# A change to a kernel

A Trainium2 kernel in raw Bass. Each change is traced through the code before it is run; then its result is given, and at the end why.

## The reference

~~~python
import numpy as np
import jax
import jax.numpy as jnp
def _softmax(x, axis=-1):
    return jax.nn.softmax(x, axis=axis)
def _gelu(x):
    return jax.nn.gelu(x, approximate=True)
def _silu(x):
    return jax.nn.silu(x)
def _sigmoid(x):
    return jax.nn.sigmoid(x)
def _layernorm(x, axis=-1, eps=1e-05):
    m = jnp.mean(x, axis=axis, keepdims=True)
    v = jnp.var(x, axis=axis, keepdims=True)
    return (x - m) / jnp.sqrt(v + eps)
def _scatter_add(tgt, idx, src, axis=0):
    return tgt.at[idx].add(src)
def _segment_sum(src, seg, n):
    return jax.ops.segment_sum(src, seg, n)
kernel_name = 'mk_rec_standalone_d1_rec_r8_b88c2e'
def setup_inputs(seed: int=0):
    np.random.seed(seed)
    _w = jnp.asarray
    def _rec_inputs():
        import jax
        import jax.numpy as jnp
        _rk = jax.random.key(seed)
        r_user = jax.random.randint(jax.random.fold_in(_rk, 1), (2048, 1), 16, 49993, jnp.int32)
        r_item = jnp.stack([jax.random.randint(jax.random.fold_in(jax.random.fold_in(_rk, 2), 0), (2048,), 1, 1000, jnp.int32), jax.random.randint(jax.random.fold_in(jax.random.fold_in(_rk, 2), 1), (2048,), 1, 1000, jnp.int32), jax.random.randint(jax.random.fold_in(jax.random.fold_in(_rk, 2), 2), (2048,), 0, 1000, jnp.int32)], axis=1)
        r_rec_his = jax.random.randint(jax.random.fold_in(_rk, 3), (2048, 200, 3), 0, 1000, jnp.int32)
        return (r_user, r_item, r_rec_his)
    r_user, r_item, r_rec_his = _rec_inputs()
    def _L0_rec_setup():
        import jax, jax.numpy as jnp
        import numpy as np
        B, L = (256, 200)
        D_FEAT = 32
        E = 3 * D_FEAT
        U = 64
        HID_ATT = 36
        H1, H2 = (200, 80)
        V_USER, V_ITEM = (6250, 1000)
        EPS = 1e-08
        def _dice(x, alpha, gamma, beta):
            mean = jnp.mean(x, axis=0, keepdims=True)
            var = jnp.var(x, axis=0, ddof=1, keepdims=True)
            xn = (x - mean) / jnp.sqrt(var + EPS) * gamma + beta
            p = jax.nn.sigmoid(xn)
            return alpha * (1.0 - p) * xn + p * xn
        key = jax.random.key(seed)
        ks = jax.random.split(key, 24)
        f = jax.random.normal
        inp = {'user': jax.random.randint(ks[0], (B, 1), 0, V_USER), 'item': jax.random.randint(ks[1], (B, 3), 0, V_ITEM), 'rec_his': jax.random.randint(ks[2], (B, L, 3), 0, V_ITEM), 'table_user': f(ks[3], (V_USER, U), dtype=jnp.float32) * 0.05, 'table_i1': f(ks[4], (V_ITEM, D_FEAT), dtype=jnp.float32) * 0.05, 'table_i2': f(ks[5], (V_ITEM, D_FEAT), dtype=jnp.float32) * 0.05, 'table_i3': f(ks[6], (V_ITEM, D_FEAT), dtype=jnp.float32) * 0.05, 'w_att1': f(ks[7], (HID_ATT, 4 * E), dtype=jnp.float32) * 0.05, 'b_att1': jnp.zeros((HID_ATT,), jnp.float32), 'w_att2': f(ks[8], (1, HID_ATT), dtype=jnp.float32) * 0.05, 'b_att2': jnp.zeros((1,), jnp.float32), 'w1': f(ks[9], (H1, 2 * E + U), dtype=jnp.float32) * 0.05, 'b1': jnp.zeros((H1,), jnp.float32), 'a1': f(ks[10], (H1,), dtype=jnp.float32) * 0.05, 'g1': jnp.ones((H1,), jnp.float32), 'be1': jnp.zeros((H1,), jnp.float32), 'w2': f(ks[11], (H2, H1), dtype=jnp.float32) * 0.05, 'b2': jnp.zeros((H2,), jnp.float32), 'a2': f(ks[12], (H2,), dtype=jnp.float32) * 0.05, 'g2': jnp.ones((H2,), jnp.float32), 'be2': jnp.zeros((H2,), jnp.float32), 'w3': f(ks[13], (1, H2), dtype=jnp.float32) * 0.05, 'b3': jnp.zeros((1,), jnp.float32)}
        return inp
    _L0_rec_all = _L0_rec_setup()
    _L0_rec_in = {k: v for k, v in _L0_rec_all.items() if k in ('table_user', 'table_i1', 'table_i2', 'table_i3', 'w_att1', 'b_att1', 'w_att2', 'b_att2', 'w1', 'b1', 'a1', 'g1', 'be1', 'w2', 'b2', 'a2', 'g2', 'be2', 'w3', 'b3')}
    del _L0_rec_all
    return {'r_user': r_user, 'r_item': r_item, 'r_rec_his': r_rec_his, 'L0_rec_table_user': _L0_rec_in['table_user'], 'L0_rec_table_i1': _L0_rec_in['table_i1'], 'L0_rec_table_i2': _L0_rec_in['table_i2'], 'L0_rec_table_i3': _L0_rec_in['table_i3'], 'L0_rec_w_att1': _L0_rec_in['w_att1'], 'L0_rec_b_att1': _L0_rec_in['b_att1'], 'L0_rec_w_att2': _L0_rec_in['w_att2'], 'L0_rec_b_att2': _L0_rec_in['b_att2'], 'L0_rec_w1': _L0_rec_in['w1'], 'L0_rec_b1': _L0_rec_in['b1'], 'L0_rec_a1': _L0_rec_in['a1'], 'L0_rec_g1': _L0_rec_in['g1'], 'L0_rec_be1': _L0_rec_in['be1'], 'L0_rec_w2': _L0_rec_in['w2'], 'L0_rec_b2': _L0_rec_in['b2'], 'L0_rec_a2': _L0_rec_in['a2'], 'L0_rec_g2': _L0_rec_in['g2'], 'L0_rec_be2': _L0_rec_in['be2'], 'L0_rec_w3': _L0_rec_in['w3'], 'L0_rec_b3': _L0_rec_in['b3']}
def reference(r_user, r_item, r_rec_his, L0_rec_table_user, L0_rec_table_i1, L0_rec_table_i2, L0_rec_table_i3, L0_rec_w_att1, L0_rec_b_att1, L0_rec_w_att2, L0_rec_b_att2, L0_rec_w1, L0_rec_b1, L0_rec_a1, L0_rec_g1, L0_rec_be1, L0_rec_w2, L0_rec_b2, L0_rec_a2, L0_rec_g2, L0_rec_be2, L0_rec_w3, L0_rec_b3):
    import jax
    import jax.numpy as jnp
    def _L0_rec_ref(user, item, rec_his, table_user, table_i1, table_i2, table_i3, w_att1, b_att1, w_att2, b_att2, w1, b1, a1, g1, be1, w2, b2, a2, g2, be2, w3, b3):
        import jax, jax.numpy as jnp
        import numpy as np
        B, L = (256, 200)
        D_FEAT = 32
        E = 3 * D_FEAT
        U = 64
        HID_ATT = 36
        H1, H2 = (200, 80)
        V_USER, V_ITEM = (6250, 1000)
        EPS = 1e-08
        def _dice(x, alpha, gamma, beta):
            mean = jnp.mean(x, axis=0, keepdims=True)
            var = jnp.var(x, axis=0, ddof=1, keepdims=True)
            xn = (x - mean) / jnp.sqrt(var + EPS) * gamma + beta
            p = jax.nn.sigmoid(xn)
            return alpha * (1.0 - p) * xn + p * xn
        user_emb = table_user[user[:, 0]]
        item_emb = jnp.concatenate([table_i1[item[:, 0]], table_i2[item[:, 1]], table_i3[item[:, 2]]], axis=1)
        ub = jnp.concatenate([table_i1[rec_his[:, :, 0]], table_i2[rec_his[:, :, 1]], table_i3[rec_his[:, :, 2]]], axis=2)
        mask = rec_his[:, :, 0] == 0
        q = jnp.broadcast_to(item_emb[:, None, :], ub.shape)
        att_in = jnp.concatenate([q, ub, q - ub, q * ub], axis=-1)
        h = att_in @ w_att1.T + b_att1
        score = (h @ w_att2.T + b_att2)[..., 0]
        score = jnp.where(mask, 0.0, score)
        browse = jnp.einsum('bl,ble->be', score, ub)
        feat = jnp.concatenate([item_emb, browse, user_emb], axis=-1)
        x = _dice(feat @ w1.T + b1, a1, g1, be1)
        x = _dice(x @ w2.T + b2, a2, g2, be2)
        x = jax.nn.sigmoid(x @ w3.T + b3)
        return x[:, 0]
    y = _L0_rec_ref(r_user, r_item, r_rec_his, L0_rec_table_user, L0_rec_table_i1, L0_rec_table_i2, L0_rec_table_i3, L0_rec_w_att1, L0_rec_b_att1, L0_rec_w_att2, L0_rec_b_att2, L0_rec_w1, L0_rec_b1, L0_rec_a1, L0_rec_g1, L0_rec_be1, L0_rec_w2, L0_rec_b2, L0_rec_a2, L0_rec_g2, L0_rec_be2, L0_rec_w3, L0_rec_b3)
    return y
_drawn_inputs = setup_inputs
def setup_inputs(seed=0):
    import zlib
    import numpy as np
    out = dict(_drawn_inputs(seed))
    spreads = {'L0_rec_b_att1': (0.0, 0.322),
     'L0_rec_b1': (0.0, 0.8),
     'L0_rec_g1': (1.0, 0.2),
     'L0_rec_be1': (0.0, 0.751),
     'L0_rec_b2': (0.0, 0.8),
     'L0_rec_g2': (1.0, 0.6),
     'L0_rec_be2': (0.0, 0.787)}
    factors = {'L0_rec_a1': 7.103, 'L0_rec_a2': 8.0}
    for name, (base, spread) in spreads.items():
        noise = np.random.default_rng([zlib.crc32(name.encode()), seed]).standard_normal(out[name].shape)
        drawn = base * np.exp(spread * noise) if base else spread * noise
        out[name] = jnp.asarray(drawn.astype(out[name].dtype))
    for name, factor in factors.items():
        out[name] = (out[name] * factor).astype(out[name].dtype)
    return out
~~~

## The kernel

This version passes the check below. Parts that the changes do not touch are left out, as marked.

~~~python
from contextlib import ExitStack
import concourse.bass as bass
from concourse import mybir
F32 = mybir.dt.float32
BF16 = mybir.dt.bfloat16
I32 = mybir.dt.int32
U32 = mybir.dt.uint32
ALU = mybir.AluOpType
ACT = mybir.ActivationFunctionType
AX = mybir.AxisListType
FEAT = (1, 2, 0)
def build(nc, r_user, r_item, r_his, table_user, table_i1, table_i2, table_i3, w_att1, b_att1,
          w_att2, b_att2, w1, b1, a1, g1, be1, w2, b2, a2, g2, be2, w3, b3, out):
    B, HIST, NF = r_his.shape
    V, D = table_i1.shape
    VU, DU = table_user.shape
    HID = w_att1.shape[0]
    H1, H2 = w1.shape[0], w2.shape[0]
    tables = (table_i1, table_i2, table_i3)
    E = NF * D
# ... lines 21 to 37 stand in the diff
        def pb(name, shape, dt=F32):
            return ctx.enter_context(nc.psum_tensor(name, shape, dt))
        def sem(name):
            return ctx.enter_context(nc.semaphore(name))
        scoretab = sb("scoretab", [128, 2, HALF // 4, 3, U, 4], BF16)
        scores_f = sb("scores_f", [HJ, HALF // 4, LO, 4])
        scores_b = sb("scores_b", [HJ, HALF // 4, 3, LO, 4], BF16)
# ... lines 45 to 59 stand in the diff
        digit_f = raw[:, :].bitcast(F32)
        digits_b = sb("digits_b", [HALF, 2, HIST * NF], BF16)
        iota_i = sb("iota_i", [POS, HI, 4], I32)
        iota_hi = sb("iota_hi", [POS, HI, 4], BF16)
        iota_lo = sb("iota_lo", [POS, LO, 4], BF16)
        identf = sb("identf", [128, 128])
        identb = sb("identb", [128, 128], BF16)
        table_blk = sb("table_blk", [HJ, LO, NF, D])
        tableT = sb("tableT", [E + 1, LO, HJ])
# ... lines 69 to 89 left out
        w1T = sb("w1T", [E, 3, 2, MH])
        w2_rows = weights_flat[0:H2, 1024:1024 + H1]
        w2T = sb("w2T", [MH, 2, H2])
# ... lines 93 to 107 left out
        sel = pb("sel", [128, 4, 512])
        hiT_ps = pb("hiT_ps", [128, 2, 1024], BF16)
        wsum_ps = pb("wsum_ps", [128, 512])
        misc = pb("misc", [128, 512])
        misc_b = misc[:, :].bitcast(BF16)
        weights_in = sem("weights_in")
        tables_in = sem("tables_in")
# ... lines 115 to 120 left out
        blk_zero = sem("blk_zero")
        const_ready = sem("const_ready")
# ... lines 123 to 127 left out
        raw_f_ready = sem("raw_f_ready")
        digit_step = sem("digit_step")
        digits_b_ready = sem("digits_b_ready")
        keep_ready = sem("keep_ready")
        hi_ready = sem("hi_ready")
        lo_ready = sem("lo_ready")
# ... lines 134 to 140 stand in the diff
        scaled_ready = sem("scaled_ready")
        wsum_full = sem("wsum_full")
        wsum_copied = sem("wsum_copied")
        scoretab_zero = sem("scoretab_zero")
        scores_split = sem("scores_split")
# ... lines 146 to 157 left out
        pool_passed = sem("pool_passed")
        pe_passed = sem("pe_passed")
# ... lines 160 to 179 stand in the diff
        FIRST = 7
        SC_LAG = 3
# ... lines 182 to 184 left out
        def _(sp):
            def await_ge(signal, value):
                sp.wait_ge(signal, value)
                if not isinstance(value, int):
                    sp.sem_inc(sp_passed, 1)
# ... lines 190 to 193 left out
            for j in range(NF):
                sp.dma_start(wa[:, :, j, :], wsrc[:, :, FEAT[j], :]).then_inc(weights_in, 16)
            sp.wait_ge(attw_ready, 1)
            sp.dma_start(w2col[0:HID, E:E + 1], w_att2.rearrange("o h -> h o")).then_inc(weights_in, 16)
            sp.dma_start(wd[0:HID, E:E + 1], b_att1.rearrange("(h o) -> h o", o=1)).then_inc(weights_in, 16)
            sp.dma_start(wd[HID:HID + 1, E:E + 1], b_att2.rearrange("(h o) -> h o", o=1)).then_inc(weights_in, 16)
# ... lines 200 to 221 stand in the diff
            def collect_sums(t, w):
                k = 4 * t + w
                await_ge(wsum_copied, 8 * k + 8)
                if not (isinstance(k, int) and k < 1):
                    await_ge(weightsum_in, NF * 16 * k)
# ... lines 227 to 233 stand in the diff
            def tile(t, last=False):
                load_rows(2 * t + 1)
                if not (isinstance(t, int) and t == 0):
# ... lines 237 to 255 left out
        def _(pool):
            n_step = [0]
            def await_ge(signal, value):
                pool.wait_ge(signal, value)
                if not isinstance(value, int):
                    pool.sem_inc(pool_passed, 1)
            def chain(ins):
                n_step[0] += 1
                ins.then_inc(pool_step, 1)
# ... lines 265 to 287 stand in the diff
                await_ge(ids_ready, 1 if isinstance(t, int) else 2 * t)
                for j in range(NF):
# ... lines 290 to 299 left out
            def split(t, n):
                k = t * STEPS + n
                hb, q0, p2 = n // 8, (n % 8) * 4, n % 2
                if n in (0, 8):
                    await_ge(keep_ready, (2 * t + hb + 1) * 2)
# ... lines 305 to 323 stand in the diff
                await_ge(scores_step, 2 * k + 1)
                pool.tensor_tensor(full, full, part[0], ALU.subtract).then_inc(scores_step, 1)
                await_ge(scores_step, 2 * k + 2)
# ... lines 327 to 335 stand in the diff
                    make_digits(2 * t + 1)
                if n == 3 and not last:
                    await_ge(misc_full, item_read(t))
                    gather_items(t + 1)
                if n == 4:
                    if not (isinstance(t, int) and t == 0):
                        await_ge(misc_full, misc_before(t, 4) + 1)
# ... lines 343 to 354 left out
            def item_read(t):
                return ITEM0 if isinstance(t, int) and t == 0 else misc_before(t - 1, 16) + 1
            chain(pool.memset(identf[:, :], 0.0))
# ... lines 358 to 367 stand in the diff
                src = item_ids[:, :, FEAT[c]] if c < NF else user_ids[:, :]
                if c == NF:
                    await_ge(user_ids_in, 16)
                chain(pool.tensor_copy(ids_raw[:, :], src))
                chain(pool.tensor_scalar(ids_neg[:, :], ids_raw[:, :], 0.0, float(rows), ALU.is_lt, ALU.mult))
                chain(pool.tensor_tensor(ids_f[:, :], ids_raw[:, :], ids_neg[:, :], ALU.add))
                chain(pool.tensor_scalar(ids_u[:, :, c], ids_f[:, :], 0.0, float(rows - 1), ALU.max, ALU.min))
            make_digits(0)
# ... lines 376 to 383 stand in the diff
                for n in range(2, STEPS + 2):
                    step(t + n // STEPS, n % STEPS)
            for n in range(2, STEPS):
                step(TILES - 1, n, last=True)
        @block.tensor
        def _(pe):
            def await_ge(signal, value):
                pe.wait_ge(signal, value)
                if not isinstance(value, int):
                    pe.sem_inc(pe_passed, 1)
            def hi_columns(s4, q, c):
                return onehot_hi[:, s4, q * HJ * 4 + c:q * HJ * 4 + c + 127 * 4 + 1:4]
# ... lines 396 to 401 stand in the diff
                    q = (s % 2) * 2 + c // 4
                    mm = pe.transpose(hiT_ps[:, s % 2, c * POS:(c + 1) * POS], hi_columns((s // 2) % 4, q, c % 4),
                                      identb[0:POS, 0:POS])
                mm.then_inc(hiT_full, 1)
            def read_scores(t, s):
                k = t * SLOTS + s
                pe.wait_ge(hiT_copied, k + 1)
# ... lines 409 to 421 stand in the diff
                n = s // 2
                pe.wait_ge(scaled_ready, t * STEPS + n + 1)
                if not (isinstance(k, int) and k < 1):
# ... lines 425 to 432 left out
            def task(what, seq, t):
# ... lines 434 to 436 left out
                if name == "attw":
                    await_ge(attw_ready, 3)
                    pe.matmul(misc[0:E, 0:1], wa[:, 0, :, :].rearrange("p j e -> p (j e)"), w2col[0:HID, E:E + 1],
                              start=True, stop=True)
                    pe.matmul(misc[0:E, 1:2], wa[:, 3, :, :].rearrange("p j e -> p (j e)"), w2col[0:HID, E:E + 1],
# ... lines 442 to 449 stand in the diff
                elif name == "w1T":
                    await_ge(small_in, 16 * N_SMALL)
# ... lines 452 to 473 left out
                elif name == "item":
                    await_ge(item_rows_in, (t + 1) * (NF * 16))
                    mm = pe.transpose(misc[0:E, 0:TILE], item_rows[:, :, :].rearrange("p j e -> p (j e)"),
                                      identf[:, :])
                elif name == "query":
                    if isinstance(t, int) and t == 0:
                        await_ge(mapq_ready, 1)
# ... lines 481 to 488 stand in the diff
                    for lo in range(LO):
                        mm = pe.matmul(misc[0:E, 0:TILE].rearrange("p (w b) -> p w b", w=4),
                                       table_blk[:, lo, :, :].rearrange("p j e -> p (j e)"),
                                       weightsum[0:HJ, :, lo, :], start=(lo == 0), stop=(lo == LO - 1))
                elif name == "userT":
                    await_ge(user_rows_in, (t + 1) * 16)
# ... lines 495 to 503 left out
            def slot(t, s, last=False):
# ... lines 505 to 518 left out
                if s >= SC_LAG:
                    add_scores(t, s - SC_LAG)
# ... lines 521 to 526 stand in the diff
            for s in range(FIRST):
                slot(0, s)
# ... lines 529 to 550 left out
        def _(act):
# ... lines 552 to 587 left out
            def task(what, seq, t):
                act.wait_ge(misc_full, seq + 1)
                name = what if isinstance(what, str) else what[0]
                if name == "attw":
                    act.activation(vcol[:, :], misc[0:E, 0:2], ACT.Copy).then_inc(vcol_ready, 1)
                    act.activation(mapq[0:E, E:E + 1], misc[0:E, 0:1], ACT.Copy)
# ... lines 594 to 601 stand in the diff
                    ins = act.activation(w1T[0:DU, 2, :, :].rearrange("p m h -> p (m h)"), misc[0:DU, 0:2 * MH], ACT.Copy)
                elif name == "w2T":
                    ins = act.activation(w2T[:, :, :].rearrange("p m h -> p (m h)"), misc[0:MH, 0:2 * H2], ACT.Copy)
                elif name == "digit":
                    kind, hb = what[1], what[2]
                    for j in range(NF):
                        ins = act.activation(
# ... lines 609 to 614 stand in the diff
                        act.wait_ge(item_kept, t)
                    ins = act.activation(item_now[0:E, :], misc[0:E, 0:TILE], ACT.Copy)
                elif name == "query":
                    ins = act.activation(queryT[:, :], misc[0:E + 1, 0:TILE], ACT.Copy)
                elif name == "scoretab":
# ... lines 620 to 629 stand in the diff
                    ins = act.activation(userT[:, :], misc[0:DU, 0:TILE], ACT.Copy)
                elif name == "layer1":
                    for m in range(2):
# ... lines 633 to 639 stand in the diff
                    copy_hiT(t + 1, 0)
                if s in in_slot:
                    what = in_slot[s]
# ... lines 643 to 651 left out
                elif not (isinstance(t, int) and t == 0):
                    copy_sums(t - 1, s - SC_LAG + SLOTS)
            act.wait_ge(blk_zero, 2)
# ... lines 655 to 660 stand in the diff
            with act.Fori(0, TILES - 1) as t:
                for s in range(FIRST, SLOTS + FIRST):
# ... lines 663 to 692 left out
            for q in range(4):
                act.wait_ge(head_full, 4 + q + 1)
                act.activation(probs[:, q * 512:(q + 1) * 512], sel[0:1, q, :], ACT.Sigmoid,
# ... lines 696 to 704 stand in the diff
                    elif n == 0:
# ... lines 706 to 760 stand in the diff
            dve.memset(item_now[E:E + 1, :], 1.0)
            dve.wait_ge(dve_tail_pre, 5)
            dve.memset(tableT[E:E + 1, :, (NF - 1) * HI:NF * HI], 1.0).then_inc(blk_zero, 1)
            dve.wait_ge(weights_in, (NF + 3) * 16)
            flat = [wa[:, a, :, :].rearrange("p j e -> p (j e)") for a in range(4)]
            dve.tensor_tensor(wd[0:HID, 0:E], flat[1], flat[2], ALU.subtract).then_inc(attw_ready, 1)
            dve.tensor_tensor(flat[0], flat[0], flat[2], ALU.add).then_inc(attw_ready, 1)
            dve.wait_ge(vcol_ready, 1)
            dve.wait_ge(const_ready, 1)
            dve.tensor_scalar(mapq[0:E, 0:E], identf[0:E, 0:E], vcol[:, 1:2], None, ALU.mult).then_inc(mapq_ready, 1)
            for hb in range(2):
# ... lines 772 to 779 stand in the diff
                for n in range(2, STEPS + 2):
                    step(t + n // STEPS, n % STEPS)
# ... lines 782 to 784 left out
            def chain(ins):
                tail_n[0] += 1
                ins.then_inc(dve_tail_pre, 1)
                dve.wait_ge(dve_tail_pre, tail_n[0])
# ... lines 789 to 839 left out
    rows = inputs["r_user"].shape[0]
# ... lines 841 to 844 left out
~~~

## The check

Each version is built for the chip and then run in the instruction-level simulator with its race detector on. The run must end, and the outputs must be finite and agree with the reference within bounds. A version can fail by a data race, a semaphore race, a deadlock, NaN or inf, wrong values, a read of memory that it has not written, or a refusal by the build. The simulator fills memory that was never written with NaN and refuses most reads of bytes that still belong to an earlier tile.

## Change 1, to the kernel above

~~~diff
--- before.py
+++ after.py
@@ -21,17 +21,19 @@
     EPS = 1e-8
     ROUND = 1.5 * 2.0 ** 23
     POS = HIST // 2
-    HI, LO = 42, 24
-    HJ, U = NF * HI, NF * LO
+    HI, LO = 40, 25
+    MID = LO // 2
+    FAR = 2.0 ** 100
+    HB = HI + 2
+    HJ, U = NF * HB, NF * LO
     TILE, HALF = 128, 64
     TILES = B // TILE
     STEPS = 16
     SLOTS = 32
     QUADS = HALF // 2
     MH = H1 // 2
-    assert HI * LO >= V and HJ <= 128 and STEPS * 8 == TILE and 2 * POS == HIST
-    FULL_HI = V // LO
-    REST = V - FULL_HI * LO
+    ROUNDS = ((0, 7), (7, 13), (13, 19), (19, 25))
+    assert HI * LO == V and HJ <= 126 and STEPS * 8 == TILE and 2 * POS == HIST
     with ExitStack() as ctx:
         def sb(name, shape, dt=F32):
             return ctx.enter_context(nc.sbuf_tensor(name, shape, dt))
@@ -45,15 +47,19 @@
         wsum_ring = sb("wsum_ring", [128, 2, U, TILE // 4])
         weightsum = sb("weightsum", [128, 4, LO, TILE // 4])
         onehot_hi = sb("onehot_hi", [POS, 4, 4 * HJ * 4 + 8], BF16)
-        onehot_lo = sb("onehot_lo", [POS, 4, 4, NF, LO, 4], BF16)
+        onehot_lo = sb("onehot_lo", [POS, 2, 4, NF, LO, 4], BF16)
         scaled_lo = sb("scaled_lo", [POS, 2, 4, 3, U, 4], BF16)
         hiT = sb("hiT", [128, 2, 8 * POS + 128 - POS], BF16)
-        picked = sb("picked", [POS, 2, 2, 4, U])
-        score = sb("score", [POS, 2, 4, 4])
+        score_j = sb("score_j", [POS, 2, 4, 4, NF])
+        score_2 = sb("score_2", [POS, 4, 4])
+        score = sb("score", [POS, 4, 4])
         score_m = sb("score_m", [POS, 4, 4])
         score_r = sb("score_r", [POS, 4, 4])
         parts = sb("parts", [POS, 2, 4, 3, 4], BF16)
         digits = sb("digits", [POS, 2, 2, QUADS, NF, 4], BF16)
+        lo_terms = sb("lo_terms", [POS, 2, QUADS, NF, 2, 4], BF16)
+        far_rows = sb("far_rows", [HI, 3, LO], BF16)
+        far = sb("far", [128, U], BF16)
         keep = sb("keep", [POS, 2, QUADS, 4])
         raw = sb("raw", [HALF, HIST * NF], I32)
         raw_f = sb("raw_f", [HALF, HIST * NF])
@@ -134,7 +140,11 @@
         hiT_full = sem("hiT_full")
         hiT_copied = sem("hiT_copied")
         sel_full = sem("sel_full")
-        picked_ready = sem("picked_ready")
+        lo_rows_ready = sem("lo_rows_ready")
+        lo_terms_ready = sem("lo_terms_ready")
+        far_made = sem("far_made")
+        far_in = sem("far_in")
+        far_zero = sem("far_zero")
         score_ready = sem("score_ready")
         split_step = sem("split_step")
         parts_ready = sem("parts_ready")
@@ -160,20 +170,22 @@
         sp_passed = sem("sp_passed")
         item_kept = sem("item_kept")
         out_done = sem("out_done")
-        prologue = (["attw"] + [("tableT", i) for i in range(6)] + ["w1T", "w1uT", "w2T"]
-                    + [("digit", 0, 0), ("digit", 1, 0), "item", "query"] + [("scoretab", r, 0) for r in range(3)])
+        def hi_rows(s4):
+            return onehot_hi[:, s4, 0:4 * HJ * 4].rearrange("p (g v c) -> p g v c", v=HB, c=4)
+        prologue = (["attw"] + [("tableT", i) for i in range(7)] + ["w1T", "w1uT", "w2T"]
+                    + [("digit", 0, 0), ("digit", 1, 0), "item", "query"] + [("scoretab", r, 0) for r in range(4)])
         DIGITS0 = prologue.index(("digit", 1, 0)) + 1
         ITEM0 = prologue.index("item") + 1
         FIN = ["userT", "finish", "layer1"]
-        in_slot = {0: ("scoretab", 0, 1), 1: ("scoretab", 1, 1), 2: ("scoretab", 2, 1),
+        in_slot = {0: ("scoretab", 0, 1), 1: ("scoretab", 1, 1), 2: ("scoretab", 2, 1), 3: ("scoretab", 3, 1),
                    4: "userT", 5: "finish", 6: "layer1", 7: ("digit", 0, 1), 8: ("digit", 1, 1),
-                   16: "item", 17: "query", 18: ("scoretab", 0, 0), 19: ("scoretab", 1, 0), 20: ("scoretab", 2, 0),
+                   16: "item", 17: "query", 18: ("scoretab", 0, 0), 19: ("scoretab", 1, 0), 20: ("scoretab", 2, 0), 21: ("scoretab", 3, 0),
                    23: ("digit", 0, 0), 24: ("digit", 1, 0)}
         order = sorted(in_slot)
         PER_TILE = len(order)
         def misc_before(t, slot):
             k = order.index(slot)
-            if isinstance(t, int) and t == 0 and slot < 3:
+            if isinstance(t, int) and t == 0 and slot < 4:
                 return len(prologue) + k
             return t * PER_TILE + (len(prologue) - len(FIN) + k)
         N_SMALL = 2 * NF + 1 + 3 + 8
@@ -200,22 +212,25 @@
             sp.wait_ge(blk_zero, 1)
             for j in range(NF):
                 src = tables[FEAT[j]]
-                sp.dma_start(table_blk[j * HI:j * HI + FULL_HI, :, j, :],
-                             src[0:FULL_HI * LO, :].rearrange("(h l) e -> h l e", l=LO)).then_inc(tables_in, 16)
-                sp.dma_start(table_blk[j * HI + FULL_HI:j * HI + FULL_HI + 1, 0:REST, j, :],
-                             src[FULL_HI * LO:V, :].rearrange("(h l) e -> h l e", l=REST)).then_inc(tables_in, 16)
+                sp.dma_start(table_blk[j * HB:j * HB + HI, :, j, :],
+                             src.rearrange("(h l) e -> h l e", l=LO)).then_inc(tables_in, 16)
+            sp.wait_ge(far_made, 3)
+            for j in range(NF):
+                c = slice(j * LO, (j + 1) * LO)
+                sp.dma_start(far[j * HB:j * HB + HI, c], far_rows[:, 0, :]).then_inc(far_in, 16)
+                sp.dma_start(far[j * HB + HI:(j + 1) * HB, c], far_rows[0:1, 1:3, :]).then_inc(far_in, 16)
             def load_rows(h):
                 await_ge(digits_b_ready, 2 * h)
                 sp.dma_start(raw[:, :], his_rows[bass.ds(h * HALF, HALF), :]).then_inc(raw_in, 16)
             def place_scores(t, hb):
                 g = 2 * t + hb
-                await_ge(scores_split, 3 * g + 3)
+                await_ge(scores_split, 4 * g + 4)
                 if isinstance(g, int) and g < 2:
                     sp.wait_ge(scoretab_zero, hb + 1)
                 else:
                     await_ge(sel_full, 16 * g - 16)
                 for j in range(NF):
-                    r = slice(j * HI, (j + 1) * HI)
+                    r = slice(j * HB, j * HB + HI)
                     sp.dma_start(scoretab[r, hb, :, :, j * LO:(j + 1) * LO, :].rearrange("p q k l b -> p (q k) (l b)"),
                                  scores_b[r, :, :, :, :].rearrange("p q k l b -> p (q k) (l b)")
                                  ).then_inc(scoretab_in, 16)
@@ -227,7 +242,7 @@
                 if w == 0 and not (isinstance(t, int) and t == 0):
                     await_ge(misc_full, misc_before(t, 5) + 1)
                 for j in range(NF):
-                    r = slice(j * HI, (j + 1) * HI)
+                    r = slice(j * HB, (j + 1) * HB)
                     sp.dma_start(weightsum[r, w, :, :].rearrange("p l b -> p (l b)"),
                                  wsum_ring[r, w % 2, j * LO:(j + 1) * LO, :].rearrange("p l b -> p (l b)")
                                  ).then_inc(weightsum_in, 16)
@@ -265,23 +280,24 @@
                 pool.wait_ge(pool_step, n_step[0])
             def make_digits(h):
                 await_ge(raw_in, (h + 1) * 16)
-                pool.tensor_copy(raw_f[:, :], raw[:, :]).then_inc(raw_f_ready, 1)
+                pool.tensor_scalar(raw_f[:, :], raw[:, :], -float(MID), None, ALU.add).then_inc(raw_f_ready, 1)
                 await_ge(raw_f_ready, h + 1)
-                pool.tensor_scalar(digit_f, raw_f[:, :], 1.0 / LO, -(LO - 1) / 2 / LO, ALU.mult, ALU.add
-                                   ).then_inc(digit_step, 1)
+                pool.tensor_scalar(digit_f, raw_f[:, :], 1.0 / LO, ROUND, ALU.mult, ALU.add).then_inc(digit_step, 1)
                 await_ge(digit_step, 2 * h + 1)
-                pool.tensor_scalar(digit_f, digit_f, ROUND, None, ALU.add).then_inc(digit_step, 1)
+                pool.tensor_scalar(digits_b[:, 1, :], digit_f, -ROUND, None, ALU.add).then_inc(digits_b_ready, 1)
+                await_ge(digits_b_ready, 2 * h + 1)
+                pool.tensor_scalar(digit_f, digit_f, -ROUND, float(LO), ALU.add, ALU.mult).then_inc(digit_step, 1)
                 await_ge(digit_step, 2 * h + 2)
-                pool.tensor_scalar(digits_b[:, 1, :], digit_f, -ROUND, float(LO), ALU.add, ALU.mult
-                                   ).then_inc(digits_b_ready, 1)
-                await_ge(digits_b_ready, 2 * h + 1)
-                pool.tensor_tensor(digits_b[:, 0, :], raw_f[:, :], digits_b[:, 1, :], ALU.subtract
-                                   ).then_inc(digits_b_ready, 1)
+                pool.tensor_tensor(digits_b[:, 0, :], raw_f[:, :], digit_f, ALU.subtract).then_inc(digits_b_ready, 1)
             def make_keep(n, hb):
                 d = [digits[:, hb, k, :, NF - 1, :] for k in range(2)]
+                lo = digits[:, hb, 0, :, :, :].rearrange("p q j c -> p (q j) c")
+                pool.tensor_tensor(lo_terms[:, hb, :, :, 1, :].rearrange("p q j c -> p (q j) c"), lo, lo, ALU.mult
+                                   ).then_inc(lo_terms_ready, 1)
                 pool.tensor_tensor(keep[:, hb, :, :], d[0], d[1], ALU.add).then_inc(keep_ready, 1)
                 await_ge(keep_ready, 2 * n + 1)
-                pool.tensor_scalar(keep[:, hb, :, :], keep[:, hb, :, :], 0.0, None, ALU.is_gt).then_inc(keep_ready, 1)
+                pool.tensor_scalar(keep[:, hb, :, :], keep[:, hb, :, :], -float(MID), None, ALU.is_gt
+                                   ).then_inc(keep_ready, 1)
             def gather_items(t):
                 pool.tensor_copy(ids_now[:, 0:NF], ids_u[:, bass.ds(t, 1), 0:NF].rearrange("p o f -> p (o f)")
                                  ).then_inc(ids_ready, 1)
@@ -305,19 +321,25 @@
                 pool.wait_ge(score_ready, 2 * k + 2)
                 if not (isinstance(k, int) and k < 2):
                     pool.wait_ge(scaled_ready, k - 1)
-                sc, kp = score[:, p2, :, :], keep[:, hb, q0:q0 + 4, :]
-                pool.tensor_tensor(score_m[:, :, :], sc, kp, ALU.mult)
-                pool.tensor_tensor(parts[:, p2, :, 0, :], sc, kp, ALU.mult).then_inc(split_step, 1)
-                pool.wait_ge(split_step, 2 * k + 1)
+                kp = keep[:, hb, q0:q0 + 4, :]
+                pool.tensor_tensor(score_2[:, :, :], score_j[:, p2, :, :, 0], score_j[:, p2, :, :, 1], ALU.add
+                                   ).then_inc(split_step, 1)
+                pool.wait_ge(split_step, 4 * k + 1)
+                pool.tensor_tensor(score[:, :, :], score_2[:, :, :], score_j[:, p2, :, :, 2], ALU.add
+                                   ).then_inc(split_step, 1)
+                pool.wait_ge(split_step, 4 * k + 2)
+                pool.tensor_tensor(score_m[:, :, :], score[:, :, :], kp, ALU.mult)
+                pool.tensor_tensor(parts[:, p2, :, 0, :], score[:, :, :], kp, ALU.mult).then_inc(split_step, 1)
+                pool.wait_ge(split_step, 4 * k + 3)
                 pool.tensor_tensor(score_r[:, :, :], score_m[:, :, :], parts[:, p2, :, 0, :], ALU.subtract)
                 pool.tensor_tensor(parts[:, p2, :, 1, :], score_m[:, :, :], parts[:, p2, :, 0, :], ALU.subtract
                                    ).then_inc(split_step, 1)
-                pool.wait_ge(split_step, 2 * k + 2)
+                pool.wait_ge(split_step, 4 * k + 4)
                 pool.tensor_tensor(parts[:, p2, :, 2, :], score_r[:, :, :], parts[:, p2, :, 1, :], ALU.subtract
                                    ).then_inc(parts_ready, 1)
             def split_scores(copied, g, r):
-                k = 3 * g + r
-                lo = slice(8 * r, 8 * r + 8)
+                k = 4 * g + r
+                lo = slice(*ROUNDS[r])
                 full, part = scores_f[:, :, lo, :], [scores_b[:, :, i, lo, :] for i in range(3)]
                 await_ge(misc_copied, copied)
                 pool.tensor_tensor(part[1], full, part[0], ALU.subtract).then_inc(scores_step, 1)
@@ -327,9 +349,9 @@
                 pool.tensor_tensor(part[2], full, part[1], ALU.subtract).then_inc(scores_split, 1)
             def step(t, n, last=False):
                 split(t, n)
-                if n in (1, 2, 3):
+                if n in (1, 2, 3, 4):
                     split_scores(misc_before(t, n - 1) + 1, 2 * t + 1, n - 1)
-                if n in (10, 11, 12) and not last:
+                if n in (10, 11, 12, 13) and not last:
                     split_scores(misc_before(t, n + 8) + 1, 2 * t + 2, n - 10)
                 if n == 0:
                     await_ge(misc_full, digit_read(t, 0))
@@ -358,10 +380,15 @@
             chain(pool.affine_select(out=identf[:, :], in_=identf[:, :], compare_op=ALU.not_equal, fill=1.0,
                                      base=0, pattern=[[-1, 128]], channel_multiplier=1))
             pool.tensor_copy(identb[:, :], identf[:, :]).then_inc(const_ready, 1)
-            chain(pool.iota(iota_i[:, :, :], pattern=[[LO, HI], [0, 4]], base=0, channel_multiplier=0))
+            chain(pool.iota(iota_i[:, :, :], pattern=[[1, HI], [0, 4]], base=0, channel_multiplier=0))
             chain(pool.tensor_copy(iota_hi[:, :, :], iota_i[:, :, :]))
-            chain(pool.iota(iota_i[:, 0:LO, :], pattern=[[1, LO], [0, 4]], base=0, channel_multiplier=0))
-            pool.tensor_copy(iota_lo[:, :, :], iota_i[:, 0:LO, :]).then_inc(const_ready, 1)
+            chain(pool.iota(iota_i[:, 0:LO, :], pattern=[[1, LO], [0, 4]], base=-MID, channel_multiplier=0))
+            chain(pool.tensor_copy(iota_lo[:, :, :], iota_i[:, 0:LO, :]))
+            column = iota_lo[0:HI, :, 0]
+            chain(pool.tensor_tensor(far_rows[:, 0, :], column, column, ALU.mult))
+            pool.tensor_scalar(far_rows[:, 0, :], far_rows[:, 0, :], -FAR, None, ALU.mult).then_inc(far_made, 1)
+            pool.tensor_scalar(far_rows[:, 1, :], column, 2.0 * FAR, None, ALU.mult).then_inc(far_made, 1)
+            pool.sem_inc(const_ready, 1)
             await_ge(item_ids_in, 16)
             for c in range(NF + 1):
                 rows = V if c < NF else VU
@@ -376,8 +403,8 @@
             gather_items(0)
             await_ge(misc_copied, DIGITS0)
             make_keep(0, 0)
-            for r in range(3):
-                split_scores(len(prologue) - 2 + r, 0, r)
+            for r in range(4):
+                split_scores(len(prologue) - 3 + r, 0, r)
             for n in range(2):
                 step(0, n)
             with pool.Fori(0, TILES - 1) as t:
@@ -396,6 +423,7 @@
             def transpose_hi(t, s):
                 k = t * SLOTS + s
                 pe.wait_ge(hi_ready, t * STEPS + s // 2 + 1)
+                pe.wait_ge(lo_rows_ready, t * STEPS + s // 2 + 1)
                 if not (isinstance(k, int) and k < 2):
                     pe.wait_ge(hiT_copied, k - 1)
                 for c in range(8):
@@ -409,13 +437,15 @@
                 if s in (0, 16):
                     pe.wait_ge(scoretab_in, (2 * t + s // 16 + 1) * (NF * 16))
                 if not (isinstance(k, int) and k < 2):
-                    pe.wait_ge(picked_ready, k - 1)
+                    pe.wait_ge(score_ready, k - 1)
                 for c in range(8):
                     b = (s % 16) * 4 + c // 2
+                    o = sel[:, 2 * (s % 2) + c // 4, (c % 4) * U:(c % 4 + 1) * U]
+                    rows = hiT[0:HJ, s % 2, c * POS:c * POS + 128]
+                    pe.matmul(o, rows, far[0:HJ, :], start=True, stop=False)
                     for i in range(3):
-                        mm = pe.matmul(sel[:, 2 * (s % 2) + c // 4, (c % 4) * U:(c % 4 + 1) * U],
-                                       hiT[0:HJ, s % 2, c * POS:c * POS + 128],
-                                       scoretab[0:HJ, s // 16, b // 4, i, :, b % 4], start=(i == 0), stop=(i == 2))
+                        mm = pe.matmul(o, rows, scoretab[0:HJ, s // 16, b // 4, i, :, b % 4],
+                                       start=False, stop=(i == 2))
                 mm.then_inc(sel_full, 1)
             def add_scores(t, s):
                 k = t * SLOTS + s
@@ -442,8 +472,8 @@
                               start=True, stop=True)
                     mm = pe.matmul(misc[0:E + 1, 2:E + 3], w2col[:, :], wd[:, :], start=True, stop=True)
                 elif name == "tableT":
-                    await_ge(tables_in, 2 * NF * 16)
-                    for i in range(4):
+                    await_ge(tables_in, NF * 16)
+                    for i in range(min(4, LO - 4 * what[1])):
                         lo = what[1] * 4 + i
                         mm = pe.transpose(misc[0:E, i * HJ:(i + 1) * HJ],
                                           table_blk[:, lo, :, :].rearrange("p j e -> p (j e)"), identf[0:HJ, 0:HJ])
@@ -481,8 +511,8 @@
                     mm = pe.matmul(misc[0:E + 1, 0:TILE], mapq[:, :], item_now[:, :], start=True, stop=True)
                 elif name == "scoretab":
                     r, hb = what[1], what[2]
-                    for i in range(8):
-                        mm = pe.matmul(misc[0:HJ, i * HALF:(i + 1) * HALF], tableT[:, 8 * r + i, :],
+                    for i, lo in enumerate(range(*ROUNDS[r])):
+                        mm = pe.matmul(misc[0:HJ, i * HALF:(i + 1) * HALF], tableT[:, lo, :],
                                        queryT[:, hb * HALF:(hb + 1) * HALF], start=True, stop=True)
                 elif name == "finish":
                     await_ge(weightsum_in, (t + 1) * (4 * NF * 16))
@@ -521,6 +551,7 @@
                 elif not (isinstance(t, int) and t == 0):
                     add_scores(t - 1, s - SC_LAG + SLOTS)
             pe.wait_ge(const_ready, 1)
+            pe.wait_ge(far_in, 2 * NF * 16)
             for seq, what in enumerate(prologue):
                 task(what, seq, 0)
             transpose_hi(0, 0)
@@ -594,8 +625,9 @@
                     ins = act.activation(mapq[E:E + 1, :], misc[E:E + 1, 2:E + 3], ACT.Copy)
                 elif name == "tableT":
                     i = what[1]
-                    ins = act.activation(tableT[0:E, 4 * i:4 * i + 4, :].rearrange("p l h -> p (l h)"),
-                                         misc[0:E, 0:4 * HJ], ACT.Copy)
+                    w = min(4, LO - 4 * i)
+                    ins = act.activation(tableT[0:E, 4 * i:4 * i + w, :].rearrange("p l h -> p (l h)"),
+                                         misc[0:E, 0:w * HJ], ACT.Copy)
                 elif name == "w1T":
                     ins = act.activation(w1T[:, 0:2, :, :].rearrange("p g m h -> p (g m h)"), misc[0:E, 0:4 * MH], ACT.Copy)
                 elif name == "w1uT":
@@ -609,6 +641,11 @@
                             digits[:, hb, kind, :, j, :].rearrange("p q (b c) -> p c q b", c=2),
                             misc_b[0:POS, 2 * j * HALF:(2 * j + 2) * HALF].rearrange("p (c q b) -> p c q b", c=2, b=2),
                             ACT.Copy)
+                        if kind == 0:
+                            ins = act.activation(
+                                lo_terms[:, hb, :, j, 0, :].rearrange("p q (b c) -> p c q b", c=2),
+                                misc_b[0:POS, 2 * j * HALF:(2 * j + 2) * HALF].rearrange("p (c q b) -> p c q b", c=2, b=2),
+                                ACT.Copy)
                 elif name == "item":
                     if not (isinstance(t, int) and t == 0):
                         act.activation(item_last[:, :], item_now[0:E, :], ACT.Copy).then_inc(item_kept, 1)
@@ -620,10 +657,10 @@
                     r, hb = what[1], what[2]
                     if r == 0 and not (isinstance(t, int) and t == 0 and hb == 0):
                         act.wait_ge(scoretab_in, (2 * t + hb) * (NF * 16))
-                    src = misc[0:HJ, :].rearrange("p (l q b) -> p l q b", l=8, b=4)
-                    act.activation(scores_f[:, :, 8 * r:8 * r + 8, :].rearrange("p q l b -> p l q b"), src, ACT.Copy)
-                    ins = act.activation(scores_b[:, :, 0, 8 * r:8 * r + 8, :].rearrange("p q l b -> p l q b"), src,
-                                         ACT.Copy)
+                    l0, l1 = ROUNDS[r]
+                    src = misc[0:HJ, 0:(l1 - l0) * HALF].rearrange("p (l q b) -> p l q b", l=l1 - l0, b=4)
+                    act.activation(scores_f[:, :, l0:l1, :].rearrange("p q l b -> p l q b"), src, ACT.Copy)
+                    ins = act.activation(scores_b[:, :, 0, l0:l1, :].rearrange("p q l b -> p l q b"), src, ACT.Copy)
                 elif name == "finish":
                     ins = act.activation(browseT[:, :], misc[0:E, 0:TILE], ACT.Copy)
                 elif name == "userT":
@@ -633,7 +670,21 @@
                         ins = act.activation(x1[:, m, bass.ds(t * TILE, TILE)], misc[0:MH, m * TILE:(m + 1) * TILE],
                                              ACT.Identity, bias=par1[:, 0, m:m + 1])
                 ins.then_inc(misc_copied, 1)
+            def lo_rows(t, n):
+                k = t * STEPS + n
+                hb, q0 = n // 8, (n % 8) * 4
+                if n in (0, 8):
+                    act.wait_ge(lo_terms_ready, 2 * t + hb + 1)
+                if not (isinstance(k, int) and k < 4):
+                    act.wait_ge(wsum_full, 2 * k - 6)
+                act.activation(hi_rows(n % 4)[:, :, HI:HB, :].rearrange("p g v c -> p g (v c)"),
+                               lo_terms[:, hb, q0:q0 + 4, :, :, :].rearrange("p q j s c -> p (q j) (s c)"), ACT.Copy
+                               ).then_inc(lo_rows_ready, 1)
             def slot(t, s, last=False):
+                if s % 2 and s < SLOTS - 3:
+                    lo_rows(t, s // 2 + 2)
+                elif s % 2 and not last:
+                    lo_rows(t + 1, s // 2 + 2 - STEPS)
                 if s < SLOTS - 1:
                     copy_hiT(t, s + 1)
                 elif not last:
@@ -655,6 +706,8 @@
             for seq, what in enumerate(prologue):
                 task(what, seq, 0)
             act.wait_ge(small_in, 16 * N_SMALL)
+            lo_rows(0, 0)
+            lo_rows(0, 1)
             copy_hiT(0, 0)
             for s in range(FIRST):
                 slot(0, s)
@@ -696,9 +749,9 @@
                                bias=b3s[:, :]).then_inc(head_copied, 1)
         @block.vector
         def _(dve):
-            def onehots(t, n):
+            def onehot(t, n, kind):
                 k = t * STEPS + n
-                hb, q0, s4 = n // 8, (n % 8) * 4, n % 4
+                hb, q0 = n // 8, (n % 8) * 4
                 if n in (0, 8):
                     if isinstance(t, int) and t == 0 and n == 0:
                         dve.wait_ge(misc_copied, DIGITS0)
@@ -706,55 +759,60 @@
                         dve.wait_ge(misc_copied, misc_before(t - 1, 24) + 1)
                     else:
                         dve.wait_ge(misc_copied, misc_before(t, 8) + 1)
-                if not (isinstance(k, int) and k < 4):
-                    dve.wait_ge(wsum_full, 2 * k - 6)
-                for kind, dst, iota, size, done in (
-                        (1, onehot_hi[:, s4, 0:4 * HJ * 4].rearrange("p (q v c) -> p q v c", v=HI, c=4), iota_hi, HI, hi_ready),
-                        (0, onehot_lo[:, s4, :, :, :, :].rearrange("p q j v c -> p (q j) v c"), iota_lo, LO, lo_ready)):
-                    src = digits[:, hb, kind, q0:q0 + 4, :, :].rearrange("p q j c -> p (q j) c")
-                    dve.tensor_tensor(dst,
-                                      src.unsqueeze(2).to_broadcast([POS, 4 * NF, size, 4]),
-                                      iota[:, :, :].unsqueeze(1).to_broadcast([POS, 4 * NF, size, 4]),
-                                      ALU.is_equal).then_inc(done, 1)
+                src = digits[:, hb, kind, q0:q0 + 4, :, :]
+                if kind == 1:
+                    if not (isinstance(k, int) and k < 4):
+                        dve.wait_ge(wsum_full, 2 * k - 6)
+                    dve.tensor_tensor(hi_rows(n % 4)[:, :, 0:HI, :],
+                                      src.rearrange("p q j c -> p (q j) c").unsqueeze(2)
+                                      .to_broadcast([POS, 4 * NF, HI, 4]),
+                                      iota_hi[:, :, :].unsqueeze(1).to_broadcast([POS, 4 * NF, HI, 4]),
+                                      ALU.is_equal).then_inc(hi_ready, 1)
+                else:
+                    if not (isinstance(k, int) and k < 2):
+                        dve.wait_ge(scaled_ready, k - 1)
+                    dve.tensor_tensor(onehot_lo[:, n % 2, :, :, :, :].rearrange("p q j v c -> p (q j) v c"),
+                                      src.rearrange("p q j c -> p (q j) c").unsqueeze(2)
+                                      .to_broadcast([POS, 4 * NF, LO, 4]),
+                                      iota_lo[:, :, :].unsqueeze(1).to_broadcast([POS, 4 * NF, LO, 4]),
+                                      ALU.is_equal).then_inc(lo_ready, 1)
             def pick(t, s):
                 k = t * SLOTS + s
                 n = s // 2
                 q0 = (s % 2) * 2
                 dve.wait_ge(sel_full, k + 1)
-                dve.wait_ge(lo_ready, t * STEPS + n + 1)
-                dve.tensor_tensor(picked[:, s % 2, :, :, :],
-                                  sel[0:POS, 2 * (s % 2):2 * (s % 2) + 2, 0:4 * U].rearrange("p q (c u) -> p q c u", c=4),
-                                  onehot_lo[:, n % 4, q0:q0 + 2, :, :, :].rearrange("p q j v c -> p q c (j v)"),
-                                  ALU.mult).then_inc(picked_ready, 1)
-                dve.wait_ge(picked_ready, k + 1)
-                dve.tensor_reduce(score[:, n % 2, q0:q0 + 2, :].rearrange("p q c -> p (q c)"),
-                                  picked[:, s % 2, :, :, :].rearrange("p q c u -> p (q c) u"), AX.X, ALU.add
-                                  ).then_inc(score_ready, 1)
+                dve.tensor_reduce(score_j[:, n % 2, q0:q0 + 2, :, :].rearrange("p q c j -> p q (c j)"),
+                                  sel[0:POS, 2 * (s % 2):2 * (s % 2) + 2, 0:4 * U].rearrange("p q (c v) -> p q c v", v=LO),
+                                  AX.X, ALU.max).then_inc(score_ready, 1)
             def scale(t, n):
                 k = t * STEPS + n
+                dve.wait_ge(lo_ready, k + 1)
                 dve.wait_ge(parts_ready, k + 1)
                 if not (isinstance(k, int) and k < 2):
                     dve.wait_ge(wsum_full, 2 * k - 2)
-                for q in range(4):
+                for i in range(3):
                     ins = dve.tensor_tensor(
-                        scaled_lo[:, n % 2, q, :, :, :],
-                        onehot_lo[:, n % 4, q, :, :, :].rearrange("p j v c -> p (j v) c").unsqueeze(1)
-                        .to_broadcast([POS, 3, U, 4]),
-                        parts[:, n % 2, q, :, :].unsqueeze(2).to_broadcast([POS, 3, U, 4]), ALU.mult)
+                        scaled_lo[:, n % 2, :, i, :, :],
+                        onehot_lo[:, n % 2, :, :, :, :].rearrange("p q j v c -> p q (j v) c"),
+                        parts[:, n % 2, :, i, :].unsqueeze(2).to_broadcast([POS, 4, U, 4]), ALU.mult)
                 ins.then_inc(scaled_ready, 1)
             def step(t, n, last=False):
                 pick(t, 2 * n)
                 pick(t, 2 * n + 1)
-                if n < STEPS - 2:
-                    onehots(t, n + 2)
-                elif not last:
-                    onehots(t + 1, n + 2 - STEPS)
+                for ahead, kind in ((2, 1), (1, 0)):
+                    if n < STEPS - ahead:
+                        onehot(t, n + ahead, kind)
+                    elif not last:
+                        onehot(t + 1, n + ahead - STEPS, kind)
                 scale(t, n)
             dve.memset(w2col[:, :], 0.0).then_inc(dve_tail_pre, 1)
             dve.memset(wd[:, :], 0.0).then_inc(dve_tail_pre, 1)
             dve.wait_ge(dve_tail_pre, 2)
             dve.memset(w2col[:, E:E + 1], 1.0).then_inc(attw_ready, 1)
             dve.memset(table_blk[:, :, :, :], 0.0).then_inc(blk_zero, 1)
+            dve.memset(far[:, :], 0.0).then_inc(far_zero, 1)
+            dve.wait_ge(far_zero, 1)
+            dve.memset(far_rows[:, 2, :], -FAR).then_inc(far_made, 1)
             dve.memset(hiT[:, :, 8 * POS:], 0.0).then_inc(dve_tail_pre, 1)
             dve.memset(onehot_hi[:, :, 4 * HJ * 4:], 0.0).then_inc(dve_tail_pre, 1)
             dve.memset(tableT[E:E + 1, :, :], 0.0).then_inc(dve_tail_pre, 1)
@@ -772,8 +830,9 @@
                 dve.memset(scoretab[:, hb, :, :, :, :].rearrange("p q k u b -> p (q k u b)").bitcast(F32), 0.0
                            ).then_inc(scoretab_zero, 1)
             dve.wait_ge(const_ready, 2)
-            onehots(0, 0)
-            onehots(0, 1)
+            onehot(0, 0, 1)
+            onehot(0, 1, 1)
+            onehot(0, 0, 0)
             for n in range(2):
                 step(0, n)
             with dve.Fori(0, TILES - 1) as t:
~~~

### Trace

1. Hunks in order.
- Constants: HI=40, LO=25, HB=42, HJ=126, U=75.
- Buffers: `onehot_lo` goes to two slots; `score_j`, `score_2`, `lo_terms`, `far_rows` and `far` are new.
- Semaphores: `picked_ready` goes; `lo_rows_ready`, `lo_terms_ready`, `far_made`, `far_in`, `far_zero` come.
- Task tables: seven `tableT` rounds, four `scoretab` rounds.
- SP: table loads, `far` loads, row strides of HB.
- Pool: centred digits, `lo_terms` squares, a three-term score sum, four split rounds, iotas, far rows.
- PE: extra wait in `transpose_hi`, a `far` matmul, counts.
- ACT: `lo_rows`, a second digit copy, round widths.
- DVE: `onehot` by kind, reduce by max, `scale` by part, `far` memsets.

2. Digits. `raw_f` = raw − 12, and `digit_f` = raw_f/25 + ROUND. For raw = 25h + l, (l − 12)/25 lies in [−0.48, 0.48], so rounding gives h. Raw 0 gives hi 0, lo −12; raw 999 gives hi 39, lo 12. Keep tests hi + lo > −12, which is false only for raw 0. This matches `rec_his[:, :, 0] == 0`.

3. The far term. A chosen hi row supplies −FAR·lo², row 40 supplies d·2FAR·lo and row 41 supplies −FAR·d², so the sum is −FAR(lo − d)². Integers to 144 fit bf16 here (144 is 9·16, and 121 needs 7 bits). At lo = d the sum is exactly 0, and elsewhere at most −2^100. The scoretab parts then add, and `ALU.max` over 25 picks the right one. Scoretab rows 40 and 41 of each block are zero, because the memset covers all rows and `place_scores` writes only `j * HB:j * HB + HI`.

4. PSUM and shapes. `sel` holds 4·75 = 300 fp32 columns per bank. Each `far` matmul has `start=True`, and the three after it add to the same columns. The skill's PSUM page says `first_mm` clears the bits of the whole bank, but earlier c groups in that bank are complete and keep their data. `misc` takes 4·126 = 504 columns for tableT and 7·64 = 448 for scoretab. Tail round 6 has width 1 on both PE and ACT. `hi_columns` ends at 3·504 + 3 + 508 = 2023, inside 2024.

5. Do the far writes come before their reads? `far_zero` precedes the third `far_made`, and SP waits for 3, two of them from Pool. Six DMAs give `far_in` 96, and PE waits `2 * NF * 16` = 96. One DMA pairs a [2, 25] destination with a [1, 2, 25] source: element counts match, but whether the builder insists on equal rank is not shown.

6. Does PE still wait long enough before overwriting `sel`? The wait is `score_ready` k − 1; slot k − 2 raises it to k − 1 when its reduce ends. That closes it. For `score_j`, DVE writes n after `scale(n-1)`, which waited on `parts_ready` n, so Pool has finished with n − 2.

7. `onehot_lo` slot n+1 reuses the slot of n − 1. Its wait `scaled_ready, k - 1` with k = n+1 asks for n scales, which `scale(n-1)` completes. `scale(t, n)` waits `lo_ready` k + 1; onehot(0,0,0) is issued before step 0, and later ones one step ahead.

8. ACT `lo_rows` at slot 2m+1 handles k = m+2 and needs `wsum_full` 2m − 2, that is slots through 2m − 3. PE adds slot 2m − 3 at its slot 2m, whose hiT copy ACT issued at slot 2m − 1. No cycle appears. At slot 29 it takes (t+1, 0), after digit slots 23 and 24. The first two calls follow the prologue, and Pool's `make_keep(0, 0)` needs only DIGITS0.

9. Counts. Split rounds: prologue copies len−3..len for r = 0..3, matching `len(prologue) - 3 + r`. For tile 0, slot 7 is index 7, giving len − 3 + 7 = len + 4, right with FIN absent.

10. Every remaining use of HI as a block stride is suspect. SP's loads, `place_scores` and `collect_sums` all moved to HB. Does anything printed still step by HI? Yes, in the DVE prologue, outside every hunk: `dve.memset(tableT[E:E + 1, :, (NF - 1) * HI:NF * HI], 1.0).then_inc(blk_zero, 1)`. With HI = 40 this covers hj 80..119. The last feature's block under HB = 42 is hj 84..125, with data at 84..123.

11. What does that row do? `tableT[:, lo, :]` is the stationary operand against `queryT`, whose row E is the `mapq` column E product: the per-query constant, made from `w_att2`, `b_att1`, `b_att2` and the item part. A row of ones in one feature's block adds that constant once per history entry. The ACT copy writes only `tableT[0:E, ...]`, so nothing repairs row E. Rows 120..123 (feature 0, hi 36..39) keep the earlier memset's 0.0, while rows 80 and 81 (block j = 1 spans 42..83, hence its hi 38 and 39) receive 1.0.

12. Size. Block 2 is FEAT 0; its ids with hi ≥ 36 are 900..999, about 10% of entries, and they lose the constant. Block 1 is FEAT 2; its ids 950..999, about 5%, add it a second time. `b_att1` has spread 0.322 and `w_att2` 0.05 over 36 entries, so the constant is near 0.1, against about 0.01 for the embedding-dependent parts. So the constant is most of the score.

13. Effect. About 30 of 200 entries per user are off by nearly the whole score. The browse sum has a random error of about sqrt(30/200), near 0.4 of its own size. Dice normalises over the batch, so that relative error in a main feature stays and reaches the output. All of it is finite. The row has been written in full, so nothing unwritten is read.

14. Weighing. The ordering checks closed; the rank of one small DMA in step 5 remains a slight build risk. The stale stride in the `tableT` ones row is certain on every schedule and shifts many scores. The forecast is a run that ends with finite outputs that differ from the reference.

Verdict before the run: it gives wrong values (chance of passing: 4 in 100).

### Result

The version gave wrong values.

~~~text
output 0 (2048,): relative error 3.980e-02 (under 2e-2 is asked for); farthest at (1067,): 0.7705094814300537 for 0.6697753667831421
~~~

## Trying a fix

Steps 10 to 12 found it: the ones row of `tableT` starts at `(NF - 1) * HI`, 80, while its block starts at 84. Misplaced per-entry constants explain finite output 0 at relative error 3.980e-02, with 0.7705 for 0.6698 at (1067,). Both bounds need `HB`.

~~~diff
--- before.py
+++ after.py
@@ -819,5 +819,5 @@
             dve.memset(item_now[E:E + 1, :], 1.0)
             dve.wait_ge(dve_tail_pre, 5)
-            dve.memset(tableT[E:E + 1, :, (NF - 1) * HI:NF * HI], 1.0).then_inc(blk_zero, 1)
+            dve.memset(tableT[E:E + 1, :, (NF - 1) * HB:NF * HB], 1.0).then_inc(blk_zero, 1)
             dve.wait_ge(weights_in, (NF + 3) * 16)
             flat = [wa[:, a, :, :].rearrange("p j e -> p (j e)") for a in range(4)]
~~~

The ones now cover columns 84 to 125, so every entry of the last feature gets the constant once and block 1 none. Columns 124 and 125 also hold ones, but `place_scores` skips those rows. The memset stays inside the 126 columns and keeps its wait and increment, so no ordering changes. The remaining risk is a second numerical slip in unprinted lines or in the far term, which would leave the error above 2e-2. Chance of passing: 93 in 100.

The patched version passed the check.

The pass confirms that the stride of the ones row was the fault behind the wrong values, and the risk of a second slip that the forecast left open did not show in this check. The patch cures it with no wait or count altered, and it gives up no part of the change; the printed lines show no other block stride by `HI`. The patched version was not run on a chip.

## Why change 1 failed

A feature's block start must use the stride its data use. Before the change `HI` was both the count of data rows and the stride, so the unchanged memset hit the last block; `HB = HI + 2` separated the two. ACT copies only `tableT[0:E, ...]`, so nothing rewrites row E. The indices are fixed in the code, so a chip would take the constant in the same wrong columns.

The trace in hindsight. Steps 10 and 11 decided it, and both hold: one searched outside the hunks for a remaining `HI` stride, the other followed the misplaced ones to the lost and doubled constant. The constant in step 12, sqrt(36) · 0.05 · 0.322, recounts to 0.097. The 0.4 in step 13 is an estimate of the browse error, which no run measured. Step 5 left open whether the builder takes the [2, 25] against [1, 2, 25] copy; both versions ran, so the build accepts it. The patched version's pass also supports the closed steps 2 to 9 in the simulator, without settling the chip.

To carry over. When a change splits one constant into a data count and a block stride, list every remaining use of the old name, unchanged lines included, and compute the range each one now covers.
